# Layer-norm statistics and part of the softmax denominator inversion moved one step earlier in a pipelined attention and FFN kernel, with one ScalarE reorder

A Trainium2 kernel in raw Bass, reviewed for correctness before it was run.

## The reference

~~~python
import numpy as np
import jax
import jax.numpy as jnp
def _softmax(x, axis=-1):
    return jax.nn.softmax(x, axis=axis)
def _gelu(x):
    return jax.nn.gelu(x, approximate=True)
def _silu(x):
    return jax.nn.silu(x)
def _sigmoid(x):
    return jax.nn.sigmoid(x)
def _layernorm(x, axis=-1, eps=1e-05):
    m = jnp.mean(x, axis=axis, keepdims=True)
    v = jnp.var(x, axis=axis, keepdims=True)
    return (x - m) / jnp.sqrt(v + eps)
def _scatter_add(tgt, idx, src, axis=0):
    return tgt.at[idx].add(src)
def _segment_sum(src, seg, n):
    return jax.ops.segment_sum(src, seg, n)
kernel_name = 'mk_prb_d1_jaxref_r4_0bb327'
def setup_inputs(seed: int=0):
    np.random.seed(seed)
    _w = jnp.asarray
    def _L0_attn_setup():
        import jax, jax.numpy as jnp
        import numpy as np
        H = 16
        SEG = 512
        DIL = 8
        BLOCK_M = 64
        key = jax.random.key(seed)
        k1, k2, k3 = jax.random.split(key, 3)
        B, M, D = (2, 2048, 256)
        x = jax.random.normal(k1, (B, M, D), dtype=jnp.float32)
        Wqkv = jax.random.normal(k2, (3 * D, D), dtype=jnp.float32) * 0.02
        Wout = jax.random.normal(k3, (D, D), dtype=jnp.float32) * 0.02
        return {'x': x, 'Wqkv': Wqkv, 'Wout': Wout}
    _L0_attn_in = _L0_attn_setup()
    def _L0_ffn_setup():
        import jax, jax.numpy as jnp
        import numpy as np
        HIDDEN = 256
        INTER = 1024
        key = jax.random.key(seed)
        k1, k2, k3, k4, k5 = jax.random.split(key, 5)
        hidden_states = jax.random.normal(k1, (4, 512, HIDDEN), dtype=jnp.float32)
        W1 = jax.random.normal(k2, (HIDDEN, INTER), dtype=jnp.float32) * (1.0 / np.sqrt(HIDDEN))
        b1 = jax.random.normal(k3, (INTER,), dtype=jnp.float32) * 0.02
        W2 = jax.random.normal(k4, (INTER, HIDDEN), dtype=jnp.float32) * (1.0 / np.sqrt(INTER))
        b2 = jax.random.normal(k5, (HIDDEN,), dtype=jnp.float32) * 0.02
        return {'hidden_states': hidden_states, 'W1': W1, 'b1': b1, 'W2': W2, 'b2': b2}
    _L0_ffn_in = _L0_ffn_setup()
    _d = {'L0_attn_x': _L0_attn_in['x'], 'L0_attn_Wqkv': _L0_attn_in['Wqkv'], 'L0_attn_Wout': _L0_attn_in['Wout'], 'L0_ffn_W1': _L0_ffn_in['W1'], 'L0_ffn_b1': _L0_ffn_in['b1'], 'L0_ffn_W2': _L0_ffn_in['W2'], 'L0_ffn_b2': _L0_ffn_in['b2']}
    _x0 = _d['L0_attn_x']
    _d['L0_attn_x'] = jax.random.normal(jax.random.fold_in(jax.random.key(seed), 1), (16, 1024, 256), dtype=_x0.dtype)
    del _x0
    return _d
def reference(L0_attn_x, L0_attn_Wqkv, L0_attn_Wout, L0_ffn_W1, L0_ffn_b1, L0_ffn_W2, L0_ffn_b2):
    def _L0_attn_ref(x, Wqkv, Wout):
        import jax, jax.numpy as jnp
        import numpy as np
        H = 16
        SEG = 512
        DIL = 8
        BLOCK_M = 64
        B, M, D = x.shape
        hd = D // H
        scale = hd ** (-0.5)
        S = M // SEG
        Kn = SEG // DIL
        nb = SEG // BLOCK_M
        qkv = jnp.einsum('bmd,ed->bme', x, Wqkv).reshape(B, M, 3, H, hd)
        qkv = jnp.transpose(qkv, (2, 0, 3, 1, 4))
        q, k, v = (qkv[0] * scale, qkv[1], qkv[2])
        q4 = q.reshape(B, H, S, SEG, hd)
        k4 = k.reshape(B, H, S, SEG, hd)[:, :, :, ::DIL]
        v4 = v.reshape(B, H, S, SEG, hd)[:, :, :, ::DIL]
        scores = jnp.einsum('bhspd,bhskd->bhspk', q4, k4)
        scores = scores.reshape(B, H, S, nb, BLOCK_M, Kn)
        c = jnp.max(scores, axis=4, keepdims=True)
        w = jnp.exp(scores - c)
        den = jnp.sum(w, axis=-1) + 1e-10
        num = jnp.einsum('bhsnmk,bhskd->bhsnmd', w, v4)
        out = num / den[..., None]
        out = out.reshape(B, H, M, hd)
        out = jnp.transpose(out, (0, 2, 1, 3)).reshape(B, M, D)
        return jnp.einsum('bmd,ed->bme', out, Wout)
    def _L0_ffn_ref(hidden_states, W1, b1, W2, b2):
        import jax, jax.numpy as jnp
        import numpy as np
        HIDDEN = 256
        INTER = 1024
        h = jax.nn.relu(jnp.einsum('bsh,hi->bsi', hidden_states, W1) + b1)
        return jnp.einsum('bsi,ih->bsh', h, W2) + b2
    x = L0_attn_x
    xn = _layernorm(x, axis=-1)
    x = x + _L0_attn_ref(xn, L0_attn_Wqkv, L0_attn_Wout) + _L0_ffn_ref(xn, L0_ffn_W1, L0_ffn_b1, L0_ffn_W2, L0_ffn_b2)
    return x
_drawn_inputs = setup_inputs
def setup_inputs(seed=0):
    import zlib
    import numpy as np
    out = dict(_drawn_inputs(seed))
    spreads = {}
    factors = {'L0_attn_Wqkv': 5.357, 'L0_attn_Wout': 5.332, 'L0_ffn_b1': 4.93, 'L0_ffn_b2': 3.541}
    for name, (base, spread) in spreads.items():
        noise = np.random.default_rng([zlib.crc32(name.encode()), seed]).standard_normal(out[name].shape)
        drawn = base * np.exp(spread * noise) if base else spread * noise
        out[name] = jnp.asarray(drawn.astype(out[name].dtype))
    for name, factor in factors.items():
        out[name] = (out[name] * factor).astype(out[name].dtype)
    return out
~~~

## The kernel before

This version passed the check below.

~~~python
from contextlib import ExitStack
import concourse.bass as bass
from concourse import mybir
F32 = mybir.dt.float32
F32R = mybir.dt.float32r
ALU = mybir.AluOpType
ACT = mybir.ActivationFunctionType
AX = mybir.AxisListType
P = 128
H = 16
HD = 16
SEG = 512
DIL = 8
BLOCK_M = 64
KEYS = SEG // DIL
T = SEG // P
NB = SEG // BLOCK_M
PB = P // NB
PAIRS = H // 2
PW = 2 * HD
PR = 3 * PW
QUADS = 2
D = H * HD
DH = D // P
EPS = 1e-5
GUARD = 1e-10
def ln_attention_ffn(nc, x, wq_t, wkv_t, wout_t, w1, b1, w2, b2, out):
    NSEG = x.shape[0] * x.shape[1] // SEG
    INTER = w1.shape[1]
    NH = INTER // P
    SCALE = float(HD) ** -0.5
    HBUF = 4
    LAG = 2
    RP = 4
    YB = 2
    PAIR_ORDER = [half * (PAIRS // 2) + j for j in range(PAIRS // 2) for half in range(DH)]
    PACKED = 16 * 3
    assert D == 256 and x.shape[2] == D and NSEG % 2 == 0 and NH == PAIRS and 2 * KEYS == P
    assert T == 4 and PB * NB == P
    x_rows = x.rearrange("b (s p t) d -> (b s) p t d", p=P, t=T)
    out_rows = out.rearrange("b (s p t) d -> (b s) p t d", p=P, t=T)
    with ExitStack() as ctx:
        def sb(name, shape, dt):
            return ctx.enter_context(nc.sbuf_tensor(name, shape, dt))
        def sem(name):
            return ctx.enter_context(nc.semaphore(name))
        identity = sb("identity", [P, P], F32)
        kv_mask = sb("kv_mask", [P, 2 * D], F32)
        head_ones = sb("head_ones", [P, PW], F32)
        minus_half = sb("minus_half", [P, T], F32)
        eps = sb("eps", [P, T], F32)
        b1_cols = sb("b1_cols", [P, NH], F32)
        b2_rows = sb("b2_rows", [P, D], F32)
        wq = [sb(f"wq_{n}", [P, DH, D], F32R) for n in ("hi", "lo")]
        wkv = [sb(f"wkv_{n}", [P, DH, 2 * D], F32R) for n in ("hi", "lo")]
        wout = [sb(f"wout_{n}", [P, DH, D], F32R) for n in ("hi", "lo")]
        w1s = [sb(f"w1_{n}", [P, DH, INTER], F32R) for n in ("hi", "lo")]
        w2s = [sb(f"w2_{n}", [P, NH, D], F32R) for n in ("hi", "lo")]
        x_raw = sb("x_raw", [P, 2, T, D], F32)
        x_b2 = sb("x_b2", [P, 2, T, D], F32)
        stats = sb("stats", [P, T, 6], F32)
        mean_var = sb("mean_var", [P, T, 2], F32)
        var_eps = sb("var_eps", [P, T], F32)
        rstd = sb("rstd", [P, T], F32)
        xn = sb("xn", [P, T, D], F32)
        xt = [sb(f"xt_{n}", [P, 2, DH, SEG], F32R) for n in ("hi", "lo")]
        xkey = [sb(f"xkey_{n}", [P, DH, P], F32R) for n in ("hi", "lo")]
        q_part = [sb(f"q_{n}", [P, DH, SEG], F32R) for n in ("hi", "lo")]
        q_pack = sb("q_pack", [P, PAIRS, SEG], F32R)
        kv = sb("kv", [P, 2, 2 * D], F32)
        k_split = sb("k_split", [P, PAIRS, 3, PW], F32R)
        k_pack = sb("k_pack", [P, PAIRS, P], F32R)
        s_max = sb("s_max", [P, PAIRS, NB], F32)
        w_exp = sb("w_exp", [P, PAIRS, SEG], F32)
        num = sb("num", [P, QUADS, SEG], F32)
        den = sb("den", [P, QUADS, SEG], F32)
        att = sb("att", [P, QUADS, SEG], F32)
        att_part = [sb(f"att_{n}", [P, 2, QUADS, SEG], F32R) for n in ("hi", "lo")]
        h_full = sb("h_full", [P, HBUF, SEG], F32)
        h_part = [sb(f"h_{n}", [P, HBUF, SEG], F32R) for n in ("hi", "lo")]
        y = sb("y", [P, 2, T, D], F32)
        w1_raw = w_exp[:].rearrange("p a b -> p (a b)")[:, 0:DH * INTER].rearrange("p (c n) -> p c n", c=DH)
        w2_raw = w_exp[:].rearrange("p a b -> p (a b)")[:, DH * INTER:].rearrange("p (c n) -> p c n", c=NH)
        wkv_raw = y[:].rearrange("p a b c -> p (a b c)")[:, 0:2 * DH * D].rearrange("p (c n) -> p c n", c=DH)
        wq_raw = y[:].rearrange("p a b c -> p (a b c)")[:, 2 * DH * D:3 * DH * D].rearrange("p (c n) -> p c n", c=DH)
        wout_raw = y[:].rearrange("p a b c -> p (a b c)")[:, 3 * DH * D:].rearrange("p (c n) -> p c n", c=DH)
        def bank(name):
            return ctx.enter_context(nc.psum_tensor(name, [P, SEG], F32))
        misc = [bank(f"misc{i}") for i in range(2)]
        h_bank = [bank(f"h_bank{i}") for i in range(2)]
        s_bank = [bank(f"s_bank{i}") for i in range(2)]
        y_bank = [bank(f"y_bank{i}") for i in range(YB)]
        const_loaded = sem("const_loaded")
        wqkv_loaded = sem("wqkv_loaded")
        w1_loaded = sem("w1_loaded")
        w2_loaded = sem("w2_loaded")
        identity_zero = sem("identity_zero")
        consts_made = sem("consts_made")
        masks_zero = sem("masks_zero")
        masks_made = sem("masks_made")
        w_hi = sem("w_hi")
        w_lo = sem("w_lo")
        x_loaded = [sem(f"x_loaded{i}") for i in range(2)]
        x_b2_ready = sem("x_b2_ready")
        stats_part = sem("stats_part")
        stats_ready = sem("stats_ready")
        var_ready = sem("var_ready")
        rstd_ready = sem("rstd_ready")
        xn_ready = sem("xn_ready")
        xt_psum = sem("xt_psum")
        xt_hi = sem("xt_hi")
        xt_lo = sem("xt_lo")
        xkey_hi = sem("xkey_hi")
        xkey_lo = sem("xkey_lo")
        q_psum = sem("q_psum")
        q_hi = sem("q_hi")
        q_lo = sem("q_lo")
        pair_packed = [sem(f"pair_packed{j}") for j in range(PAIRS // 2)]
        kv_psum = sem("kv_psum")
        kv_ready = sem("kv_ready")
        k_hi = sem("k_hi")
        k_lo = sem("k_lo")
        kt_psum = sem("kt_psum")
        k_packed = sem("k_packed")
        s_psum = sem("s_psum")
        max_ready = sem("max_ready")
        s_shifted = sem("s_shifted")
        w_ready = sem("w_ready")
        pv_psum = sem("pv_psum")
        num_ready = sem("num_ready")
        den_ready = sem("den_ready")
        rden_ready = sem("rden_ready")
        att_ready = sem("att_ready")
        att_hi = sem("att_hi")
        att_lo = sem("att_lo")
        h_psum = sem("h_psum")
        h_ready = sem("h_ready")
        h_hi = sem("h_hi")
        h_lo = sem("h_lo")
        h_used = sem("h_used")
        y_psum = sem("y_psum")
        y_ready = sem("y_ready")
        y_stored = [sem(f"y_stored{i}") for i in range(2)]
        def wait(eng, s, value):
            if not isinstance(value, int) or value > 0:
                eng.wait_ge(s, value)
        def iterations(eng, step):
            def fixed(s):
                step(s, s % 2, s >= 0, 0 <= s + 1 < NSEG, s + 2 < NSEG, s + 3 < NSEG)
            for s in range(-2, 2):
                fixed(s)
            with eng.Fori(1, NSEG // 2 - 2) as half:
                step(half * 2, 0, True, True, True, True)
                step(half * 2 + 1, 1, True, True, True, True)
            for s in range(NSEG - 4, NSEG):
                fixed(s)
        splits = [(wkv_raw, wkv, wqkv_loaded, 32), (wq_raw, wq, wqkv_loaded, 32), (w1_raw, w1s, w1_loaded, 16),
                  (w2_raw, w2s, w2_loaded, 32), (wout_raw, wout, w2_loaded, 32)]
        def f32(tile):
            return tile.bitcast(F32)
        block = ctx.enter_context(nc.Block())
        @block.sync
        def _(sp):
            def load_x(seg, par):
                sp.dma_start(x_raw[:, par], x_rows[seg]).then_inc(x_loaded[par], 16)
            def step(s, par, ffn, attention, norm, load):
                if isinstance(s, int) and s == -2:
                    load_x(0, 0)
                if isinstance(s, int) and s == -2:
                    sp.dma_start(wq_raw, wq_t.rearrange("(c p) n -> p c n", p=P)).then_inc(wqkv_loaded, 16)
                    sp.dma_start(wkv_raw, wkv_t.rearrange("(c p) n -> p c n", p=P)).then_inc(wqkv_loaded, 16)
                    sp.dma_start(w1_raw, w1.rearrange("(c p) n -> p c n", p=P)).then_inc(w1_loaded, 16)
                    sp.dma_start(w2_raw, w2.rearrange("(c p) n -> p c n", p=P)).then_inc(w2_loaded, 16)
                    sp.dma_start(wout_raw, wout_t.rearrange("(c p) n -> p c n", p=P)).then_inc(w2_loaded, 16)
                    sp.dma_start(b1_cols[:], b1).then_inc(const_loaded, 16)
                    sp.dma_start(b2_rows[:], b2.partition_broadcast(P)).then_inc(const_loaded, 16)
                if load:
                    wait(sp, x_b2_ready, s + 2)
                    wait(sp, xn_ready, s + 2)
                    load_x(s + 3, 1 - par)
                if norm:
                    wait(sp, q_hi, (s + 3) * DH)
                    wait(sp, q_lo, (s + 3) * DH)
                    for j in range(PAIRS // 2):
                        for r, part in enumerate((0, 1, 0)):
                            sp.dma_start(f32(q_pack[PW * r:PW * (r + 1), j::PAIRS // 2, :]),
                                         f32(q_part[part][PW * j:PW * (j + 1)])).then_inc(pair_packed[j], 16)
                if ffn:
                    wait(sp, y_ready, (s + 1) * YB)
                    sp.dma_start(out_rows[s], y[:, par]).then_inc(y_stored[par], 16)
            iterations(sp, step)
            for par in range(2):
                sp.wait_ge(y_stored[par], 16 * (NSEG // 2))
        @block.gpsimd
        def _(pool):
            pool.memset(minus_half[:], -0.5).then_inc(consts_made, 1)
            pool.memset(eps[:], EPS).then_inc(consts_made, 1)
            pool.memset(identity[:], 0.0).then_inc(identity_zero, 1)
            pool.wait_ge(identity_zero, 1)
            pool.affine_select(out=identity[:], in_=identity[:], compare_op=ALU.not_equal, fill=1.0,
                               base=0, pattern=[[-1, P]], channel_multiplier=1).then_inc(consts_made, 1)
            def inverse_deviation(s):
                wait(pool, stats_ready, s + 3)
                wait(pool, xn_ready, s + 2)
                wait(pool, consts_made, 3)
                pool.tensor_tensor(var_eps[:], mean_var[:, :, 1], eps[:], ALU.add).then_inc(var_ready, 1)
                wait(pool, var_ready, s + 3)
                pool.tensor_tensor(rstd[:], var_eps[:], minus_half[:], ALU.pow).then_inc(rstd_ready, 1)
            def hidden_lo(s, i):
                n = s * NH + i
                wait(pool, h_ready, n + 1)
                wait(pool, h_hi, n + 1)
                wait(pool, h_used, n - HBUF + 1)
                pool.tensor_tensor(h_part[1][:, i % HBUF], h_full[:, i % HBUF], f32(h_part[0][:, i % HBUF]),
                                   ALU.subtract).then_inc(h_lo, 1)
            def attention_out(s, quad):
                wait(pool, rden_ready, (s * QUADS + quad + 1) * (RP // QUADS))
                wait(pool, num_ready, s * QUADS + quad + 1)
                wait(pool, att_hi, (s - 1) * QUADS + quad + 1)
                pool.tensor_tensor(att[:, quad], num[:, quad], den[:, quad], ALU.mult).then_inc(att_ready, 1)
            def attention_lo(s, quad, par):
                wait(pool, att_ready, s * QUADS + quad + 1)
                wait(pool, att_hi, s * QUADS + quad + 1)
                pool.tensor_tensor(att_part[1][:, par, quad], att[:, quad], f32(att_part[0][:, par, quad]),
                                   ALU.subtract).then_inc(att_lo, 1)
            def residual(s, par):
                if isinstance(s, int) and s == -1:
                    pool.wait_ge(const_loaded, 32)
                wait(pool, x_loaded[1 - par], residual_loads(s, par))
                wait(pool, y_ready, s * YB)
                pool.tensor_tensor(x_b2[:, 1 - par], x_raw[:, 1 - par],
                                   b2_rows[:].unsqueeze(1).to_broadcast([P, T, D]), ALU.add).then_inc(x_b2_ready, 1)
            def residual_loads(s, par):
                return (s + 1 - (1 - par)) * 8 + 16
            def step(s, par, ffn, attention, norm, load):
                for i in range(LAG, NH):
                    if ffn:
                        hidden_lo(s, i)
                    if i == 2 and attention:
                        residual(s, par)
                    if i == 3 and norm:
                        inverse_deviation(s)
                    if i in (4, 6) and ffn:
                        attention_out(s, i // 2 - 2)
                    if i in (5, 7) and ffn:
                        attention_lo(s, i // 2 - 2, par)
                if attention:
                    for i in range(LAG):
                        hidden_lo(s + 1, i)
            iterations(pool, step)
        @block.scalar
        def _(act):
            def split_hi(n):
                raw, parts, loaded, count = splits[n]
                act.wait_ge(loaded, count)
                act.copy(parts[0][:], raw).then_inc(w_hi, 1)
            def hidden(s, i):
                n = s * NH + i
                if isinstance(n, int) and n == 0:
                    act.wait_ge(const_loaded, 32)
                wait(act, h_psum, n + 1)
                wait(act, h_lo, n - HBUF + 1)
                wait(act, h_used, n - HBUF + 1)
                act.activation(h_part[0][:, i % HBUF], h_bank[i % 2][:], ACT.Relu,
                               bias=b1_cols[:, i:i + 1]).then_inc(h_hi, 1)
                act.activation(h_full[:, i % HBUF], h_bank[i % 2][:], ACT.Relu,
                               bias=b1_cols[:, i:i + 1]).then_inc(h_ready, 1)
            def exponential(s, n):
                pair = PAIR_ORDER[n]
                wait(act, s_shifted, (s + 1) * PAIRS + n + 1)
                act.activation(w_exp[:, pair], w_exp[:, pair], ACT.Exp).then_inc(w_ready, 1)
            def attention_hi(s, quad, par):
                wait(act, att_ready, s * QUADS + quad + 1)
                wait(act, y_psum, (s - 1) * YB)
                act.copy(att_part[0][:, par, quad], att[:, quad]).then_inc(att_hi, 1)
            def attention_drain(s, quad):
                n = (s + 1) * QUADS + quad + 1
                wait(act, pv_psum, n)
                wait(act, att_ready, n - QUADS)
                act.copy(num[:, quad], misc[0][:]).then_inc(num_ready, 1)
                act.add(den[:, quad], misc[1][:], GUARD).then_inc(den_ready, 1)
            def step(s, par, ffn, attention, norm, load):
                if isinstance(s, int) and s == -1:
                    for n in range(2, len(splits)):
                        split_hi(n)
                for i in range(LAG, NH):
                    if attention:
                        exponential(s, i - LAG)
                    if ffn:
                        hidden(s, i)
                        if i in (5, 7):
                            attention_hi(s, i // 2 - 2, par)
                if norm:
                    for c in range(DH):
                        wait(act, xt_psum, (s + 2) * DH + c + 1)
                        act.copy(xt[0][:, par, c], misc[c][:]).then_inc(xt_hi, 1)
                        act.copy(xkey[0][:, c].rearrange("p (a k) -> p a k", a=2),
                                 misc[c][:, 0:P:2].unsqueeze(1).to_broadcast([P, 2, KEYS])).then_inc(xkey_hi, 1)
                if attention:
                    exponential(s, PAIRS - 2)
                    exponential(s, PAIRS - 1)
                if norm:
                    wait(act, kv_ready, s + 3)
                    act.copy(k_split[:, :, 0:2], kv[:, par, 0:D].rearrange("p (a d) -> p a d", a=PAIRS)
                             .unsqueeze(2).to_broadcast([P, PAIRS, 2, PW])).then_inc(k_hi, 1)
                    for m in range(DH):
                        wait(act, q_psum, (s + 2) * DH + m + 1)
                        act.copy(q_part[0][:, m], h_bank[m][:]).then_inc(q_hi, 1)
                if attention:
                    attention_drain(s, 0)
                if norm:
                    for quad in range(QUADS):
                        wait(act, kt_psum, (s + 2) * QUADS + quad + 1)
                        act.copy(k_pack[0:PR, 4 * quad:4 * quad + 4].rearrange("p a k -> p (a k)"),
                                 s_bank[quad][0:PR]).then_inc(k_packed, 1)
                if attention:
                    for i in range(LAG):
                        hidden(s + 1, i)
                    attention_drain(s, 1)
            for n in range(2):
                split_hi(n)
            iterations(act, step)
        @block.vector
        def _(dve):
            def split_lo(n):
                raw, parts, loaded, count = splits[n]
                dve.wait_ge(loaded, count)
                dve.wait_ge(w_hi, n + 1)
                dve.tensor_tensor(parts[1][:], raw, f32(parts[0][:]), ALU.subtract).then_inc(w_lo, 1)
            dve.memset(kv_mask[:], 0.0).then_inc(masks_zero, 1)
            dve.memset(head_ones[:], 0.0).then_inc(masks_zero, 1)
            dve.wait_ge(masks_zero, 2)
            mask = kv_mask[:].rearrange("p (w a b d) -> p w a b d", w=2, a=PAIRS, b=2)
            for b in range(2):
                rows = slice(b * KEYS, (b + 1) * KEYS)
                dve.memset(mask[rows, 0, :, b, :], SCALE).then_inc(masks_made, 1)
                dve.memset(mask[rows, 1, :, b, :], 1.0).then_inc(masks_made, 1)
                dve.memset(head_ones[rows, b * HD:(b + 1) * HD], 1.0).then_inc(masks_made, 1)
            def statistics(s, par):
                wait(dve, x_loaded[par], (s + 2 - par) * 8 + 16)
                for t in range(T):
                    op = dve.bn_stats(stats[:, t], x_raw[:, par, t])
                op.then_inc(stats_part, 1)
            def mean_variance(s):
                for t in range(T):
                    op = dve.bn_aggr(mean_var[:, t], stats[:, t])
                op.then_inc(stats_ready, 1)
            def statistics_done(s):
                wait(dve, stats_part, s + 3)
                wait(dve, var_ready, s + 2)
            def normalise(s, par):
                wait(dve, stats_ready, s + 3)
                wait(dve, rstd_ready, s + 3)
                wait(dve, xt_psum, (s + 2) * DH)
                for t in range(T):
                    op = dve.tensor_scalar(xn[:, t], x_raw[:, par, t], mean_var[:, t, 0:1], rstd[:, t:t + 1],
                                           ALU.subtract, ALU.mult)
                op.then_inc(xn_ready, 1)
            def shift_scores(s, n):
                pair = PAIR_ORDER[n]
                ps = s_bank[n % 2][:].rearrange("p (t n i) -> p t n i", t=T, n=NB)
                wait(dve, s_psum, (s + 1) * PAIRS + n + 1)
                dve.tensor_reduce(s_max[:, pair], ps.rearrange("p t n i -> p n t i"), AX.XY,
                                  ALU.max).then_inc(max_ready, 1)
                if n == 0:
                    wait(dve, pv_psum, (s + 1) * QUADS)
                wait(dve, max_ready, (s + 1) * PAIRS + n + 1)
                top = s_max[:, pair].unsqueeze(1).unsqueeze(3).to_broadcast([P, T, NB, PB])
                dve.tensor_tensor(w_exp[:, pair].rearrange("p (t n i) -> p t n i", t=T, n=NB), ps, top,
                                  ALU.subtract).then_inc(s_shifted, 1)
            def invert_den(s, part):
                quad, n = part // (RP // QUADS), part % (RP // QUADS)
                columns = slice(n * SEG * QUADS // RP, (n + 1) * SEG * QUADS // RP)
                wait(dve, den_ready, s * QUADS + quad + 1)
                dve.reciprocal(den[:, quad, columns], den[:, quad, columns]).then_inc(rden_ready, 1)
            def transposed_lo(s, par):
                for c in range(DH):
                    wait(dve, xt_hi, (s + 2) * DH + c + 1)
                    wait(dve, xkey_hi, (s + 2) * DH + c + 1)
                    dve.tensor_tensor(xt[1][:, par, c], misc[c][:], f32(xt[0][:, par, c]),
                                      ALU.subtract).then_inc(xt_lo, 1)
                    dve.tensor_tensor(xkey[1][:, c].rearrange("p (a k) -> p a k", a=2),
                                      misc[c][:, 0:P:2].unsqueeze(1).to_broadcast([P, 2, KEYS]),
                                      f32(xkey[0][:, c]).rearrange("p (a k) -> p a k", a=2),
                                      ALU.subtract).then_inc(xkey_lo, 1)
            def project_in(s, par):
                if isinstance(s, int) and s == -2:
                    dve.wait_ge(masks_made, 6)
                wait(dve, kv_psum, s + 3)
                dve.tensor_tensor(kv[:, par], misc[0][:], kv_mask[:], ALU.mult).then_inc(kv_ready, 1)
                wait(dve, kv_ready, s + 3)
                wait(dve, k_hi, s + 3)
                dve.tensor_tensor(k_split[:, :, 2], kv[:, par, 0:D].rearrange("p (a d) -> p a d", a=PAIRS),
                                  f32(k_split[:, :, 0]), ALU.subtract).then_inc(k_lo, 1)
                for m in range(DH):
                    wait(dve, q_hi, (s + 2) * DH + m + 1)
                    dve.tensor_tensor(q_part[1][:, m], h_bank[m][:], f32(q_part[0][:, m]),
                                      ALU.subtract).then_inc(q_lo, 1)
            def step(s, par, ffn, attention, norm, load):
                if isinstance(s, int) and s == -1:
                    for n in range(2, len(splits)):
                        split_lo(n)
                for n in range(PAIRS):
                    if n == 6 and norm:
                        transposed_lo(s, par)
                    if attention:
                        shift_scores(s, n)
                    if n == 0 and norm:
                        statistics(s, par)
                        statistics_done(s)
                    if n == 1 and norm:
                        mean_variance(s)
                    if 1 <= n <= RP and ffn:
                        invert_den(s, n - 1)
                    if n == 2 and norm:
                        normalise(s, par)
                if norm:
                    project_in(s, par)
                if ffn:
                    wait(dve, x_b2_ready, s + 1)
                    wait(dve, y_stored[par], (s - par) * 8)
                    for b in range(YB):
                        wait(dve, y_psum, s * YB + b + 1)
                        dve.tensor_tensor(y[:, par, 2 * b:2 * b + 2],
                                          y_bank[b][:].rearrange("p (t d) -> p t d", t=2),
                                          x_b2[:, par, 2 * b:2 * b + 2], ALU.add).then_inc(y_ready, 1)
            for n in range(2):
                split_lo(n)
            iterations(dve, step)
        @block.tensor
        def _(pe):
            def three_products(ps, pairs, start, stop, alone=True):
                for c, (stationary, moving) in enumerate(pairs):
                    for n, (a, b) in enumerate(((0, 0), (0, 1), (1, 0))):
                        mm = pe.matmul(ps, stationary[a], moving[b], start=start and c == 0 and n == 0,
                                       stop=stop and c == len(pairs) - 1 and n == 2, skip_group_check=not alone)
                return mm
            def first_product(s, i, par, attention=True):
                n = s * NH + i
                if isinstance(n, int) and n == 0:
                    pe.wait_ge(w_lo, 3)
                if i < 2 and attention:
                    wait(pe, q_lo, (s + 1) * DH + i + 1)
                elif i >= 2:
                    wait(pe, h_ready, n - 1)
                three_products(h_bank[i % 2][:],
                               [([w[:, c, i * P:(i + 1) * P] for w in w1s], [x_[:, par, c] for x_ in xt])
                                for c in range(DH)], True, True).then_inc(h_psum, 1)
            def second_product(s, i):
                n = s * NH + i
                if isinstance(s, int) and s == 0 and i == 0:
                    pe.wait_ge(w_lo, len(splits))
                wait(pe, h_hi, n + 1)
                wait(pe, h_lo, n + 1)
                for t in range(T):
                    if i == 0 and t % 2 == 0:
                        wait(pe, y_ready, (s - 1) * YB + t // 2 + 1)
                    mm = three_products(y_bank[t // 2][:, (t % 2) * D:(t % 2 + 1) * D],
                                        [([h[:, i % HBUF, t * P:(t + 1) * P] for h in h_part],
                                          [w[:, i, :] for w in w2s])], i == 0 and t % 2 == 0, False, alone=False)
                mm.then_inc(h_used, 1)
            def output_product(s, par):
                wait(pe, att_hi, (s + 1) * QUADS)
                wait(pe, att_lo, (s + 1) * QUADS)
                for t in range(T):
                    mm = three_products(y_bank[t // 2][:, (t % 2) * D:(t % 2 + 1) * D],
                                        [([a[:, par, m, t * P:(t + 1) * P] for a in att_part],
                                          [w[:, m, :] for w in wout]) for m in range(DH)],
                                        False, t % 2 == 1, alone=False)
                    if t % 2 == 1:
                        mm.then_inc(y_psum, 1)
            def scores(s, n):
                pair = PAIR_ORDER[n]
                if n % 2 == 0:
                    wait(pe, pair_packed[n // 2], (s + 2) * PACKED)
                wait(pe, s_shifted, (s + 1) * PAIRS + n - 1)
                if n < 2:
                    wait(pe, k_packed, (s + 2) * QUADS)
                pe.matmul(s_bank[n % 2][:], k_pack[0:PR, pair], q_pack[0:PR, pair], start=True,
                          stop=True).then_inc(s_psum, 1)
            def transpose_x(s, first):
                wait(pe, xn_ready, s + 3)
                if isinstance(s, int) and s == -2:
                    pe.wait_ge(consts_made, 3)
                for c in range(DH):
                    wait(pe, (num_ready, den_ready)[c], (s + 1) * QUADS)
                    if first:
                        wait(pe, (kv_ready, xt_lo)[c], (s + 2) * (1, DH)[c])
                    for t in range(T):
                        mm = pe.transpose(misc[c][:, t * P:(t + 1) * P], xn[:, t, c * P:(c + 1) * P], identity[:])
                    mm.then_inc(xt_psum, 1)
            def keys_values(s, par):
                if isinstance(s, int) and s == -2:
                    pe.wait_ge(w_lo, 2)
                for ready in (xt_hi, xt_lo, xkey_hi, xkey_lo):
                    wait(pe, ready, (s + 3) * DH)
                three_products(misc[0][:], [([k[:, c] for k in xkey], [w[:, c] for w in wkv]) for c in range(DH)],
                               True, True).then_inc(kv_psum, 1)
            def transpose_k(s):
                wait(pe, k_hi, s + 3)
                wait(pe, k_lo, s + 3)
                wait(pe, s_shifted, (s + 2) * PAIRS)
                for quad in range(QUADS):
                    for j in range(PAIRS // QUADS):
                        pair = quad * (PAIRS // QUADS) + j
                        mm = pe.transpose(s_bank[quad][0:PR, j * P:(j + 1) * P],
                                          f32(k_split[:, pair]).rearrange("p a d -> p (a d)"), identity[:])
                    mm.then_inc(kt_psum, 1)
            def queries(s, par):
                for m in range(DH):
                    wait(pe, h_ready, s * NH + NH - 1 + m)
                    three_products(h_bank[m][:], [([w[:, c, m * P:(m + 1) * P] for w in wq],
                                                   [x_[:, par, c] for x_ in xt]) for c in range(DH)],
                                   True, True).then_inc(q_psum, 1)
            def weighted_values(s, quad, par, norm):
                wait(pe, w_ready, (s + 1) * PAIRS + PAIRS - (QUADS - 1 - quad))
                for b, (drained, stationary) in enumerate((
                        (num_ready, lambda p: kv[:, 1 - par, D + 32 * p:D + 32 * p + 32]),
                        (den_ready, lambda p: head_ones[:]))):
                    if quad == 0 and norm:
                        wait(pe, kv_ready, s + 3)
                        wait(pe, xt_lo, (s + 3) * DH)
                    else:
                        wait(pe, drained, (s + 1) * QUADS + quad)
                    for j in range(PAIRS // QUADS):
                        pair = quad * (PAIRS // QUADS) + j
                        mm = pe.matmul(misc[b][32 * j:32 * j + 32, :], stationary(pair), w_exp[:, pair],
                                       start=True, stop=True)
                mm.then_inc(pv_psum, 1)
            def step(s, par, ffn, attention, norm, load):
                for i in range(LAG, NH):
                    if attention:
                        scores(s, i - LAG)
                    if ffn:
                        first_product(s, i, par)
                        if i == NH - 1 and norm:
                            transpose_x(s, False)
                        second_product(s, i - LAG)
                if norm and not ffn:
                    transpose_x(s, True)
                if attention:
                    scores(s, PAIRS - 2)
                if ffn:
                    second_product(s, NH - 2)
                if attention:
                    scores(s, PAIRS - 1)
                if norm:
                    keys_values(s, par)
                    queries(s, par)
                if ffn:
                    second_product(s, NH - 1)
                if attention:
                    weighted_values(s, 0, par, norm)
                if norm:
                    transpose_k(s)
                if attention:
                    for i in range(LAG):
                        first_product(s + 1, i, 1 - par, norm)
                    weighted_values(s, 1, par, norm)
                if ffn:
                    output_product(s, par)
            iterations(pe, step)
def kernel(L0_attn_x, L0_attn_Wqkv, L0_attn_Wout, L0_ffn_W1, L0_ffn_b1, L0_ffn_W2, L0_ffn_b2):
    import numpy as np
    import concourse.bacc as bacc
    from concourse.bass_utils import run_bass_kernel_spmd
    wqkv = np.asarray(L0_attn_Wqkv)
    arrays = {
        "x": np.asarray(L0_attn_x),
        "wq_t": wqkv[:D].T,
        "wkv_t": wqkv[D:].T,
        "wout_t": np.asarray(L0_attn_Wout).T,
        "w1": np.asarray(L0_ffn_W1),
        "b1": np.asarray(L0_ffn_b1).reshape(-1, P).T,
        "w2": np.asarray(L0_ffn_W2),
        "b2": np.asarray(L0_ffn_b2),
    }
    arrays = {name: np.ascontiguousarray(a) for name, a in arrays.items()}
    nc = bacc.Bacc("TRN2", target_bir_lowering=False, num_devices=1)
    args = [nc.dram_tensor(name, a.shape, mybir.dt.from_np(a.dtype), kind="ExternalInput").ap()
            for name, a in arrays.items()]
    out = nc.dram_tensor("out", arrays["x"].shape, F32, kind="ExternalOutput").ap()
    ln_attention_ffn(nc, *args, out)
    r = run_bass_kernel_spmd(nc, [arrays], core_ids=[0])
    return r.results[0]["out"]
~~~

## The change

The change shortens the critical chain at the start of each pipeline step. Statistics and inverse deviation for segment s+3 now run at the end of step s, with a prologue for segment 0, so `normalise(s + 2, par)` can start as soon as the second score tile is shifted. The first quad of denominators is inverted in the step that produces it, and only the second quad is left for the next step. On ScalarE the last `hidden` of a segment goes ahead of an exponential, so that TensorE and GpSimd get it sooner.

~~~diff
--- before.py
+++ after.py
@@ -199,13 +199,13 @@
             pool.wait_ge(identity_zero, 1)
             pool.affine_select(out=identity[:], in_=identity[:], compare_op=ALU.not_equal, fill=1.0,
                                base=0, pattern=[[-1, P]], channel_multiplier=1).then_inc(consts_made, 1)
             def inverse_deviation(s):
-                wait(pool, stats_ready, s + 3)
-                wait(pool, xn_ready, s + 2)
+                wait(pool, stats_ready, s + 1)
+                wait(pool, xn_ready, s)
                 wait(pool, consts_made, 3)
                 pool.tensor_tensor(var_eps[:], mean_var[:, :, 1], eps[:], ALU.add).then_inc(var_ready, 1)
-                wait(pool, var_ready, s + 3)
+                wait(pool, var_ready, s + 1)
                 pool.tensor_tensor(rstd[:], var_eps[:], minus_half[:], ALU.pow).then_inc(rstd_ready, 1)
             def hidden_lo(s, i):
                 n = s * NH + i
                 wait(pool, h_ready, n + 1)
@@ -237,17 +237,18 @@
                     if ffn:
                         hidden_lo(s, i)
                     if i == 2 and attention:
                         residual(s, par)
-                    if i == 3 and norm:
-                        inverse_deviation(s)
                     if i in (4, 6) and ffn:
                         attention_out(s, i // 2 - 2)
                     if i in (5, 7) and ffn:
                         attention_lo(s, i // 2 - 2, par)
                 if attention:
                     for i in range(LAG):
                         hidden_lo(s + 1, i)
+                if load:
+                    inverse_deviation(s + 3)
+            inverse_deviation(0)
             iterations(pool, step)
         @block.scalar
         def _(act):
             def split_hi(n):
@@ -283,12 +284,15 @@
                 if isinstance(s, int) and s == -1:
                     for n in range(2, len(splits)):
                         split_hi(n)
                 for i in range(LAG, NH):
+                    if i == NH - 1 and ffn:
+                        hidden(s, i)
                     if attention:
                         exponential(s, i - LAG)
                     if ffn:
-                        hidden(s, i)
+                        if i < NH - 1:
+                            hidden(s, i)
                         if i in (5, 7):
                             attention_hi(s, i // 2 - 2, par)
                 if norm:
                     for c in range(DH):
@@ -336,23 +340,23 @@
                 dve.memset(mask[rows, 0, :, b, :], SCALE).then_inc(masks_made, 1)
                 dve.memset(mask[rows, 1, :, b, :], 1.0).then_inc(masks_made, 1)
                 dve.memset(head_ones[rows, b * HD:(b + 1) * HD], 1.0).then_inc(masks_made, 1)
             def statistics(s, par):
-                wait(dve, x_loaded[par], (s + 2 - par) * 8 + 16)
+                wait(dve, x_loaded[par], (s - par) * 8 + 16)
                 for t in range(T):
                     op = dve.bn_stats(stats[:, t], x_raw[:, par, t])
                 op.then_inc(stats_part, 1)
             def mean_variance(s):
                 for t in range(T):
                     op = dve.bn_aggr(mean_var[:, t], stats[:, t])
                 op.then_inc(stats_ready, 1)
             def statistics_done(s):
-                wait(dve, stats_part, s + 3)
-                wait(dve, var_ready, s + 2)
+                wait(dve, stats_part, s + 1)
+                wait(dve, var_ready, s)
             def normalise(s, par):
-                wait(dve, stats_ready, s + 3)
-                wait(dve, rstd_ready, s + 3)
-                wait(dve, xt_psum, (s + 2) * DH)
+                wait(dve, stats_ready, s + 1)
+                wait(dve, rstd_ready, s + 1)
+                wait(dve, xt_psum, s * DH)
                 for t in range(T):
                     op = dve.tensor_scalar(xn[:, t], x_raw[:, par, t], mean_var[:, t, 0:1], rstd[:, t:t + 1],
                                            ALU.subtract, ALU.mult)
                 op.then_inc(xn_ready, 1)
@@ -404,27 +408,34 @@
                     if n == 6 and norm:
                         transposed_lo(s, par)
                     if attention:
                         shift_scores(s, n)
-                    if n == 0 and norm:
-                        statistics(s, par)
-                        statistics_done(s)
                     if n == 1 and norm:
-                        mean_variance(s)
-                    if 1 <= n <= RP and ffn:
-                        invert_den(s, n - 1)
-                    if n == 2 and norm:
-                        normalise(s, par)
+                        normalise(s + 2, par)
+                    if n in (2, 4) and ffn:
+                        invert_den(s, RP // QUADS + n // 2 - 1)
                 if norm:
                     project_in(s, par)
+                if attention:
+                    invert_den(s + 1, 0)
+                if load:
+                    statistics(s + 3, 1 - par)
+                    statistics_done(s + 3)
+                if attention:
+                    invert_den(s + 1, 1)
+                if load:
+                    mean_variance(s + 3)
                 if ffn:
                     wait(dve, x_b2_ready, s + 1)
                     wait(dve, y_stored[par], (s - par) * 8)
                     for b in range(YB):
                         wait(dve, y_psum, s * YB + b + 1)
                         dve.tensor_tensor(y[:, par, 2 * b:2 * b + 2],
                                           y_bank[b][:].rearrange("p (t d) -> p t d", t=2),
                                           x_b2[:, par, 2 * b:2 * b + 2], ALU.add).then_inc(y_ready, 1)
+            statistics(0, 0)
+            statistics_done(0)
+            mean_variance(0)
             for n in range(2):
                 split_lo(n)
             iterations(dve, step)
         @block.tensor
~~~

## The check

The check is the build for the chip, then a run in the instruction-level simulator with its race detector on. The run must end, and the outputs must be finite and agree with the reference within bounds. The ways it can end:

A. it passes
B. a data race: two accesses to the same memory (SBUF, PSUM or DRAM) that nothing orders, a PSUM bank conflict among them
C. a semaphore race: a wait that different increments can meet, or an increment or clear that is not ordered with a wait and can change what the wait sees
D. deadlock or hang: instructions wait on each other for ever, whether the build finds the cycle, the simulator stops, or the run times out
E. NaN or inf turns up in an output or on the way
F. wrong values: finite, but they differ from the reference by more than the check allows
G. a read of memory that was never written or still holds another tile's data, or an access out of bounds
H. the build refuses the kernel: no space, an operand or instruction that the hardware rules do not allow, or a check of the builder such as low-precision accumulation
I. the chip stops the program with an error

## The review, before the run

**Re-indexing.** The helpers now take the segment itself. `statistics(0, 0)` plus `statistics(s + 3, 1 - par)` under `load` (s = -2..28, NSEG = 32) covers segments 0..31 once. `inverse_deviation(0)` plus `inverse_deviation(s + 3)` matches it. `normalise(s + 2, par)` under `norm` (s = -2..29) also covers 0..31. The load count `(s - par) * 8 + 16` gives 16 for segments 0 and 1 and 32 for segments 2 and 3, on the right parity.

**stats, mean_var.** Order on VectorE is normalise(s+2), statistics(s+3), mean_variance(s+3).
- `stats` is overwritten after normalise waited `stats_ready` s+3, so the earlier bn_aggr has finished.
- bn_aggr reads `stats` behind `stats_part` s+4. That wait is needed: the Trainium skill's page "VectorE: DVE Perf Modes" says the drain does not protect a same-engine read after write.
- `mean_var` is overwritten after `var_ready` s+3, so the GpSimd read is done. VectorE's own read in normalise(s+2) is finished because `transposed_lo` at n = 6 waited `xt_hi`, which follows `xt_psum` and `xn_ready`.

**rstd, var_eps.** inverse_deviation(s+3) waits `xn_ready` s+3, so normalise(s+2) has read `rstd`. That also implies the previous pow has read `var_eps`.

**x_raw.** Segment s+3 is loaded after `x_b2_ready` s+2 and `xn_ready` s+2, so segment s+1 is fully used. Both waits follow the previous load's completion, so one `x_loaded` semaphore never has two loads in flight.

**den.** Parts 0 and 1 of segment s+1 run at the end of step s. Parts 2 and 3 of segment s run at n = 2 and 4, since `RP // QUADS + n // 2 - 1` gives 2 and 3. `rden_ready` therefore still rises in part order, and the pool thresholds 4s+2 and 4s+4 hold. Parts 0 and 1 wait `den_ready` 2(s+1)+1, raised by `attention_drain(s, 0)`. ScalarE rewrites `den[:, quad]` only after `att_ready`. Part 0 of segment 0 falls in step -1, and that of segment 31 in step 30.

**Lost indirect ordering.** This deserves the least trust. `rden_ready` for quad 0 used to follow the previous segment's y addition, and now precedes it. The question is whether attention_out(s, 0) can overwrite `att` before attention_lo(s-1, 0) has read it. For s ≤ 30 `residual` waits `y_ready` 2s, which follows output_product(s-1) and its `att_lo` wait. At s = 31 there is no residual. There hidden_lo(31, 4) waits `h_used` 8·31+1, raised by second_product(31, 0), which TensorE issues after output_product(30) waited `att_lo`. It is closed. `att_part` is still guarded by `att_hi`, behind ScalarE's `y_psum` wait.

**Deadlock.** In the work moved to the end of step s VectorE now waits for three things from other engines.
- `den_ready`: needs `pv_psum` and attention_out(s, 0). The latter's `rden_ready` came from step s-1.
- The load of s+3: needs residual(s) early in the step, which needs `y_ready` 2s from step s-1.
- `var_ready` s+3: needs GpSimd's end of step s-1.

None needs the y addition that follows. GpSimd's closing inverse_deviation(s+3) needs only work ahead of that addition, and normalise in the next step waits on it after its own mean_variance. The prologue needs only the first x load and the constants.

**ScalarE reorder.** hidden(s, 7) needs first_product(s, 7). Ahead of that lie scores(s, 5), which needs score shifts up to n = 3, and `h_ready` 8s+6. Neither needs exponential(s, 5). Exponentials keep their order, so the `w_ready` counts hold, and `queries` still waits `h_ready` before reusing each h bank.

**Other.** PSUM banks, shapes, dtypes and arithmetic are unchanged. xn reuse still waits `xt_psum`. The last steps drop `load`, `norm` and `attention` in the right order. Symbolic waits have the same affine form as before.

A 93%, B 3%, C 1%, D 1.5%, E 0.3%, F 0.5%, G 0.2%, H 0.4%, I 0.1%.
Forecast: A.

## The result

The version passed the check.

## Which parts matter

Each of these was run through the same check:

- the change without its part at lines 203 to 207 (from `wait(pool, stats_ready, s + 3)`) of the kernel before: deadlocked ("DeadlockException: Deadlock detected! / simulate(): machine quiescent with 21 timeline(s) still parked — deadlock: /   core 0 I-1628: parked on SemWait { wait: SyncWait { sync_type: semaphore, id: 116, ant_name: Some("rstd_ready"), wait_mode: sem_ge_imm, wait_value: Some(1), wait_reg: None }, receive_overhead_ns: 7 }")
- the change without its part at lines 290 to 340 (from `hidden(s, i)`) of the kernel before: deadlocked ("DeadlockException: Deadlock detected! / simulate(): machine quiescent with 25 timeline(s) still parked — deadlock: /   core 0 I-1650: parked on SemWait { wait: SyncWait { sync_type: semaphore, id: 110, ant_name: Some("x_loaded0"), wait_mode: sem_ge_imm, wait_value: Some(32), wait_reg: None }, receive_overhead_ns: 7 }")
- the change without its part at lines 349 to 354 (from `wait(dve, stats_part, s + 3)`) of the kernel before: deadlocked ("DeadlockException: Deadlock detected! / simulate(): machine quiescent with 17 timeline(s) still parked — deadlock: /   core 0 I-1615: parked on SemWait { wait: SyncWait { sync_type: semaphore, id: 113, ant_name: Some("stats_part"), wait_mode: sem_ge_imm, wait_value: Some(3), wait_reg: None }, receive_overhead_ns: 11 }")

## Why

**What the runs decide.** The whole change passed the simulator with its race detector on. Three versions, each with one part left out, deadlocked, and each message fits one stale offset. The helpers now take the segment itself, so the old `s + 3` asks for two increments too many when called with 0.

- **GpSimd offsets left out.** `inverse_deviation(0)` stands ahead of `iterations(pool, step)` and would wait `stats_ready` 3. VectorE raises it to 1 in its prologue, then in its first step reaches `normalise(s + 2, par)` with s = -2, which waits `rstd_ready` 1. The next `mean_variance` is later in that step, so neither engine moves. The message names `rstd_ready`, value 1.
- **`x_loaded` offset left out, together with the `if i < NH - 1:` guard of the ScalarE reorder.** `statistics(0, 0)` is VectorE's first use of x and would wait (0 + 2 - 0) * 8 + 16 = 32. Segment 0 gives 16. The second load into slot 0 is segment 2, at s = -1, behind `wait(sp, xn_ready, s + 2)`, that is, behind `normalise` of segment 0 further down VectorE's own queue. The message names `x_loaded0`, value 32.
- **`statistics_done` and `normalise` offsets left out.** `statistics_done(0)` would wait `stats_part` 3. One increment precedes it, and all further ones come later in the same queue. The message names `stats_part`, value 3.

**Why the counts hold.** NSEG is 32, and `load` is true for s = -2..28. With the prologue, `statistics`, `mean_variance` and `inverse_deviation` each cover segments 0..31 once. The `norm` steps, s = -2..29, give `normalise` the same 32.

**Single buffers used again.** `stats`, `mean_var` and `rstd` have one copy each.
- bn_stats of segment s+3 follows `normalise` of s+2, which waited `stats_ready` s+3, so the previous bn_aggr is done.
- bn_aggr follows `wait(dve, var_ready, s)`, so GpSimd has read `mean_var`. VectorE's own reads are finished because `transposed_lo` waited `xt_hi`, which lies behind `xn_ready`.
- `wait(pool, xn_ready, s)` keeps `rstd` until it has been used. By reading, `wait(pool, stats_ready, s + 1)` orders the new pow after `normalise` as well, because the bn_aggr that raises it follows the `transposed_lo` that waited `xt_hi` (no run drops either wait).

**den.** Quad 0 of segment s+1 is inverted at the end of step s, and quad 1 of segment s at n = 2 and 4. So `rden_ready` still rises in part order and meets 4s+2 and 4s+4. ScalarE rewrites `den` only after `att_ready`. With the two quads' order swapped, `rden_ready` would release `attention_out` for a quad not yet inverted (not run).

**att.** `rden_ready` for quad 0 no longer follows the previous segment's y addition. `hidden_lo(s, 4)` stands before `attention_out(s, 0)` on GpSimd and waits `h_used` 8s+1. `second_product(s, 0)` raises that after `output_product(s - 1)` waited `att_lo`. The older read of `att` is therefore finished.

**No new cycle.** At the end of step s VectorE waits `den_ready` 2s+3, the load of s+3 and `var_ready` s+3. The first two rest on `attention_out(s, 0)` and `residual(s)`, released by `rden_ready` and `y_ready` from step s-1. The third comes from GpSimd's end of step s-1. None waits for the y addition that follows.

**Not settled.** The ScalarE reorder was never tested alone: the part that holds its `if i < NH - 1:` guard also holds the `x_loaded` offset, and the inserted early call of `hidden(s, i)` lies outside that part's lines. No run removes the `den` split, the `var_ready` wait or the `att` ordering alone; for these the passing run and the code are the only support.

## On a chip

The pass says nothing of whether the moved work saves time on a chip; nothing shown measures it. `stats_part`, `stats_ready` and `xn_ready` are raised only by the last of four operations, which rests on VectorE finishing its operations in order: the Trainium skill's page "PSUM — Partial Sum Buffer" calls the VectorE queue strict FIFO, and no chip run is shown.

## The review in hindsight

The forecast was right. The deciding steps were counting `load` with the prologue to exactly 32 segments and checking that nothing VectorE now waits for at the end of a step depends on the y addition after it. Asking what the early `rden_ready` had silently ordered before was the best question in the review.

One argument is correct but longer than it needs to be, and one list is incomplete. The `att` question is closed through `residual` for s ≤ 30 and through `hidden_lo(31, 4)` only for the last step, while `hidden_lo(s, 4)` closes it for every s by itself. The ScalarE paragraph lists what precedes `first_product(s, 7)` on TensorE but leaves out `second_product(s, 4)`, which waits `h_hi` and `h_lo` 8s+5. `h_hi` comes from `hidden(s, 4)`, earlier on ScalarE, and `h_lo` from GpSimd's `hidden_lo(s, 4)` after it; neither needs `exponential(s, 5)`, so nothing changes.

## What to carry to other kernels

When a helper's argument changes meaning, recompute every wait inside it for the first call. In the three partial versions here, a stale offset of two asked for increments that could come only after the blocked wait itself had passed. When work moves ahead of a wait, list what that wait ordered by accident and find the line that orders it now. Count prologue calls plus guarded loop calls against the number of segments for each semaphore.
